# A change to a kernel

A Trainium2 kernel in raw Bass. Each change is traced through the code before it is run; then its result is given, and at the end why.

## The inputs

The reference program's inputs, by name, type and shape:

~~~text
x: float32 [16, 56, 128]
ctx_1024: float32 [16, 1500, 128]
mask_BxSxS2_ik1: int32 [16, 56, 1500]
g_xattn: float32 [2]
g_ffn: float32 [2]
L0_xattn_Wq: float32 [128, 128]
L0_xattn_bq: float32 [128]
L0_xattn_Wk: float32 [128, 128]
L0_xattn_bk: float32 [128]
L0_xattn_Wv: float32 [128, 128]
L0_xattn_bv: float32 [128]
L0_xattn_Wo: float32 [128, 128]
L0_xattn_bo: float32 [128]
L0_ffn_gate_w: float32 [128, 8]
L0_ffn_w1: float32 [8, 128, 512]
L0_ffn_b1: float32 [8, 512]
L0_ffn_w2: float32 [8, 512, 128]
L0_ffn_b2: float32 [8, 128]
L1_xattn_wq_kernel: float32 [128, 128]
L1_xattn_wq_bias: float32 [128]
L1_xattn_wk_kernel: float32 [128, 128]
L1_xattn_wk_bias: float32 [128]
L1_xattn_wv_kernel: float32 [128, 128]
L1_xattn_wv_bias: float32 [128]
L1_xattn_wo_kernel: float32 [128, 128]
L1_xattn_wo_bias: float32 [128]
L1_ffn_gate_W: float32 [128, 8]
L1_ffn_W1: float32 [8, 128, 64]
L1_ffn_b1: float32 [8, 64]
L1_ffn_W2: float32 [8, 64, 128]
L1_ffn_b2: float32 [8, 128]
L1_ffn_Ws1: float32 [128, 64]
L1_ffn_bs1: float32 [64]
L1_ffn_Ws2: float32 [64, 128]
L1_ffn_bs2: float32 [128]
L1_ffn_route_scale: float32 []
~~~

## The kernel

This version passes the check below. Parts that the changes do not touch are left out, as marked.

~~~python
from contextlib import ExitStack
import concourse.bass as bass
from concourse import mybir
ALU = mybir.AluOpType
ACT = mybir.ActivationFunctionType
AX = mybir.AxisListType
F32 = mybir.dt.float32
F16 = mybir.dt.float16
I32 = mybir.dt.int32
LAYERS = 2
B, S, D, S2 = 16, 56, 128, 1500
H = 16
HD = D // H
PAIRS = H // 2
PR = 2 * HD
G = B // 2
T = 2 * S
NB = LAYERS * B
KT, KP = 12, 125
CH, CW = 3, 500
KPC = CW // KP
KW = 128
VW = PR + 2
MASK0 = 3 * PR
SHIFT0 = MASK0 + S
ROWS = SHIFT0 + 2
SHIFT0_L0 = 3 * PR
ROWS_L0 = SHIFT0_L0 + 2
HALF = 64
HP = PAIRS // 2
SHW = CW // 2
RING = 4
NMAX = CH * PAIRS
MAXES_PER_KT = NMAX // KT
E_LAG = 3
AV_LAG = E_LAG + 2
QK_SCALE = 4.0
EXP_SCALE = 1.0 / (QK_SCALE * QK_SCALE * float(HD) ** 0.5)
BIG = 32768.0
EPS = 1e-5
E0, F0C = 8, 4
E1, F1 = 8, 64
NE = 8
COLS = {}
# ... lines 45 to 50 left out
NCOLS = _at
BO, GX, GF, RS, NBC = 0, 2 * D, 2 * D + 2, 2 * D + 4, 2 * D + 5
def has_k(s):
    return -1 <= s <= NB - 2
def has_v(s):
    return 0 <= s <= NB - 1
def has_m(s):
    return 0 <= s <= NB - 1
def has_q(s):
    return s % 2 == 1 and -1 <= s <= NB - 3
def has_a(s):
    return s % 2 == 1 and 3 <= s <= NB + 1
def has_f(s):
    return s % 2 == 0 and 4 <= s <= NB + 2
def has_end(s):
    return s % 2 == 1 and 5 <= s <= NB + 3
def has_mask(s):
    return s == 4 or s % 2 == 0 and B <= s <= NB - 4
def sums_last(s):
    return s == NB + 1
def ends(s):
    return s == NB + 3
def is_batch(n):
    return 0 <= n < NB
def layer_of(n):
    return n // B
def tile_at(kt, lag):
    return (1, kt - lag) if kt >= lag else (2, kt - lag + KT)
def kv_uses(s):
    uses = []
    if has_k(s):
        uses += [(2, "k0", 1), (4, "k1", 1), (6, "k2", 1)]
    if has_v(s):
        first = 7 if has_f(s) else 8
        uses += [(first, "v0", 1), (first + 1, "v1", 1), (10, "v2", 1)]
    return uses
def fh_uses(s):
    uses = []
    if has_q(s):
        uses += [(2, "qT", 2), (3, "q", 2)] if s < 0 else [(4, "qT", 2), (6, "q", 2)]
    if has_a(s):
        uses += [(10, "h0", 1), (11, "h1", 1)]
    if has_f(s) and layer_of(s - 3) == 0:
        uses += [(e - 2, f"h{e}", 1) for e in range(2, 8)]
    return uses
def fy_uses(s):
    uses = []
    if has_m(s - 1):
        uses.append((0, "ct", 1))
    if has_end(s) and not sums_last(s):
        uses += [(1, "y2", 0), (2, "y3", 1), (4, "yb", 1)]
    if is_batch(s - 2):
        uses.append((5, "sum", 1))
    if sums_last(s):
        uses += [(5, "y0", 0), (5, "y1", 1), (6, "yb", 1)]
    if has_a(s):
        uses += [(7, "y", 1)] + [(7, "y2", 0), (7, "y3", 1)] * sums_last(s) + [(9, "xT", 1), (10, "lg", 1)]
    if has_f(s):
        uses.append((7, "gT", 1))
    if has_f(s) and not sums_last(s + 1):
        uses += [(10, "y0", 0), (10, "y1", 1)]
    return sorted(uses, key=lambda u: u[0])
def issued_before(uses, s, kt):
    if kt > 0:
        return [(0, u[1]) for u in uses(s) if u[0] == kt - 1]
    return [(1, u[1]) for u in uses(s - 1) if u[0] == KT - 1]
def experts_of(l, i):
    if l == 0:
        return 2 * i, 2 * i + 1
    e = 4 * (i // 2) + i % 2
    return e, e + 2
def raw_columns(e):
    return slice(F0C * 128 * (e % 7), F0C * 128 * (e % 7 + 1))
def gelu_parts(s):
    return 0 if not has_f(s) else 4 if layer_of(s - 3) == 0 else 2
def columns_of(e):
    return slice(D * (e % 4), D * (e % 4 + 1))
def before(uses, s, freed=False):
    return sum(u[2] if freed else 1 for t in range(-1, s) for u in uses(t))
def upto(uses, s, name, freed=False):
    n = before(uses, s, freed)
    for u in uses(s):
        n += u[2] if freed else 1
        if u[1] == name:
            return n
    raise KeyError((s, name))
def links(s):
# ... lines 138 to 145 left out
        n += 2 + 3 * (layer_of(s - 2) == 0)
    if has_f(s):
        n += 6 + 3 * (layer_of(s - 3) == 1)
    if ends(s):
        n += 4
    return n
def pool_links(s):
    n = 0
    if has_q(s):
        n += 3
    if is_batch(s - 2):
        n += 1
    if has_a(s):
        n += 2
    if has_end(s) and not ends(s):
        n += 3
    return n
def opens_layer(n):
    return n in (B, B + 1)
def b_total(n, c):
    return sum(96 if layer_of(t) == 0 else 80 if opens_layer(t) and c == CH - 1 else 64 for t in range(n + 1))
def q_total(n):
    return sum(96 if layer_of(t) == 0 else 64 if opens_layer(t) else 48 for t in range(n + 1))
def qexp_total(n):
    return sum(32 if layer_of(t) == 0 else 16 for t in range(n % 2, n + 1, 2))
class Step:
    def __init__(self, s):
        self.s = s
    def at(self, f):
        return f(self.s)
STEPS = range(-1, NB + 4)
def run_steps(step):
    for s in STEPS:
        step(Step(s))
def build(nc, x, ctxT, mask, wpack, bqrow, bcast, wo, bvc, w1_0, w2_0, b2_0, w1_1, w2_1, b2_1, ws2, bs1, out):
    with ExitStack() as ctx:
        def sb(name, shape, dt=F32):
            return ctx.enter_context(nc.sbuf_tensor(name, shape, dt))
        def ps(name, shape):
            return ctx.enter_context(nc.psum_tensor(name, shape, F32))
        def sem(name):
            return ctx.enter_context(nc.semaphore(name))
        W = sb("W", [128, NCOLS])
        def w(name):
            a, b = COLS[name]
            return W[:, a:b]
        bq_row = sb("bq_row", [1, LAYERS * D])
        bc = sb("bc", [128, NBC])
        gains = sb("gains", [128, 4])
# ... lines 195 to 211 left out
        X = sb("X", [T, G * D])
        C = sb("C", [128, S2])
# ... lines 214 to 223 left out
        V = sb("V", [128, 2, KT, PAIRS, VW])
        P = sb("P", [128, RING, PAIRS * T])
# ... lines 226 to 247 left out
        ct = sb("ct", [2 * PAIRS, T], F16)
        OM = sb("OM", [128, 2, T])
        rden = sb("rden", [128, T])
        ON = sb("ON", [128, 2, 2, S])
        XF = sb("XF", [T, D])
# ... lines 253 to 265 left out
        HR = sb("HR", [128, E0 * F0C, T])
        w1raw = HR[:, :, :].rearrange("p c t -> p (c t)")
        ysc = sb("ysc", [T, 2, 4, D])
        acc = sb("acc", [T, 2, D])
# ... lines 270 to 306 left out
        fy_ready, fy_free = sem("fy_ready"), sem("fy_free")
# ... lines 308 to 311 left out
        ysum_done = sem("ysum_done")
        gelu_done = sem("gelu_done")
        w1_hi, w1_split = sem("w1_hi"), sem("w1_split")
        x_done = sem("x_done")
        dve_link, pool_link = sem("dve_link"), sem("pool_link")
        stored = sem("stored")
        passed = sem("passed")
        block = ctx.enter_context(nc.Block())
        def apart(eng):
            eng.sem_inc(passed, 1)
        def groups(f):
            return lambda s: sum(f(t) for t in range(-1, s))
        q_count, a_count, f_count, end_count = groups(has_q), groups(has_a), groups(has_f), groups(has_end)
        gelu_count = groups(gelu_parts)
        mask_count = groups(lambda t: has_q(t) and t + 1 >= B)
        def xg(g):
            return X[:, D * (g % G):D * (g % G + 1)]
        maskraw_count = groups(has_mask)
        def queries(eng, n):
            for row, part in ((0, qhi), (PR, qhi), (2 * PR, qlo)):
                if layer_of(n) == 0:
                    for h in range(2):
                        at = HALF * h + row
                        eng.dma_start(qmax[at:at + PR, n % 2, 0:HP, :, :],
                                      part[HALF * h:HALF * (h + 1), n % 2, :, :]).then_inc(qmax_in, 16)
                else:
                    eng.dma_start(qmax[row:row + PR, n % 2, :, :, :], part[:, n % 2, :, :]).then_inc(qmax_in, 16)
            if opens_layer(n):
                eng.dma_start(qmax[MASK0:SHIFT0, n % 2, :, :, :].rearrange("s p j q -> s (p j) q"),
                              pick[:, :].unsqueeze(1).broadcast_to([S, H, S])).then_inc(qmax_in, 16)
        @block.sync
        def _(sp):
            sp.dma_start(W[:, 0:2 * D], wpack[:, 0:2 * D]).then_inc(wk_in, 16)
            sp.dma_start(xg(0), x[0:T, :]).then_inc(x0_in, 16)
            for c in range(CH):
                sp.dma_start(C[:, c * CW:(c + 1) * CW], ctxT[0, :, c * CW:(c + 1) * CW]).then_inc(c0_in[c], 16)
# ... lines 348 to 351 left out
            def late_loads(s):
                if s == 1:
                    sp.wait_ge(init_w, 4)
                    sp.dma_start(b2x[0:NE, 0, :], b2_0).then_inc(f_in, 16)
                    sp.dma_start(b2x[:, 1, :], b2_1).then_inc(f_in, 16)
                    sp.dma_start(ws2b[:, :], ws2).then_inc(f_in, 16)
                    sp.dma_start(bs1b[:, :], bs1).then_inc(f_in, 16)
                    sp.dma_start(maskin[:, :], mask[0]).then_inc(mask_in, 16)
# ... lines 360 to 401 left out
            def step(st):
                s = st.s
                if has_m(s - 1):
                    sp.wait_ge(fy_free, st.at(lambda s: upto(fy_uses, s, "ct", True)))
                    apart(sp)
                    for h in range(2):
# ... lines 408 to 440 left out
                if has_k(s):
                    if s >= 0:
                        key_chunk(st, 1, 0)
                    if has_q(s) and s >= 0:
                        sp.wait_ge(fh_free, st.at(lambda s: upto(fh_uses, s, "q", True)))
                        apart(sp)
                    if s >= 1:
# ... lines 448 to 460 left out
            run_steps(step)
            sp.wait_ge(x_done, 2 * G - 1)
            sp.dma_start(out[0:(G - 1) * T, :].rearrange("(g t) d -> t g d", g=G - 1),
                         X[:, 0:(G - 1) * D].rearrange("t (g d) -> t g d", g=G - 1)).then_inc(stored, 16)
            sp.wait_ge(x_done, 2 * G)
            sp.dma_start(out[(G - 1) * T:, :], X[:, (G - 1) * D:]).then_inc(stored, 16)
            sp.wait_ge(stored, 32)
        @block.gpsimd
        def _(pool):
# ... lines 470 to 489 left out
            def links_before(s):
                return sum(pool_links(t) for t in range(-1, s))
            def low_part(st, c):
                if not has_k(st.s):
                    return
                cols = slice(c * CW, (c + 1) * CW)
                pool.wait_ge(kv_free, st.at(lambda s: upto(kv_uses, s, f"k{c}", True)))
                apart(pool)
                if st.s >= 0:
                    pool.wait_ge(kop_in[c], b_total(st.s, c))
                    apart(pool)
                nc.gpsimd.tensor_copy(khi[:, cols], kfull[:, c, :]).then_inc(khi_done, 1)
                pool.wait_ge(khi_done, st.at(lambda s: CH * (s + 1) + c + 1))
                nc.gpsimd.tensor_tensor(klo[:, cols], kfull[:, c, :], khi[:, cols], ALU.subtract).then_inc(klo_done, 1)
            def expert_low(st, i):
                if st.s in (2, 3):
                    e = 4 * (st.s - 2) + i
                    pool.wait_ge(w1_hi, e + 1)
                    apart(pool)
                    nc.gpsimd.tensor_tensor(w1lo[:, e, :], w1raw[:, raw_columns(e)], w1hi[:, e, :], ALU.subtract
                                            ).then_inc(w1_split, 1)
            def mask_part(st, c):
                if has_q(st.s) and st.s + 1 >= B:
                    cols = slice(c * CW, (c + 1) * CW)
                    pool.wait_ge(kop_in[c], b_total(st.s, c))
                    apart(pool)
                    nc.gpsimd.tensor_copy(maskop[:, cols], maskraw[:, cols]).then_inc(maskop_done, 1)
            def step(st):
                s = st.s
                linked = [0]
                def link(ins):
                    linked[0] += 1
                    ins.then_inc(pool_link, 1)
                    pool.wait_ge(pool_link, links_before(s) + linked[0])
                if has_q(s):
# ... lines 525 to 532 left out
                    if s >= 1:
                        pool.wait_ge(fh_ready, upto(fh_uses, s - 2, "qT"))
                        apart(pool)
                    nc.gpsimd.tensor_scalar(xnq[:, :], xg((s + 1) // 2), mvq[:, 0:1], rkq[:, :],
                                            ALU.subtract, ALU.mult).then_inc(xnq_done, 1)
                low_part(st, 0)
                expert_low(st, 0)
# ... lines 540 to 543 left out
                if is_batch(s - 2):
                    l = layer_of(s - 2)
                    pool.wait_ge(fy_free, upto(fy_uses, s, "sum", True))
                    apart(pool)
                    if s >= 4:
                        pool.wait_ge(fy_ready, upto(fy_uses, s - 2 + (s + 1) % 2, "y"))
                        apart(pool)
                    link(nc.gpsimd.tensor_tensor(OM[:, s % 2, :], OM[:, s % 2, :], rden[:, :], ALU.mult))
                    nc.gpsimd.tensor_tensor(ON[:, :, s % 2, :], OM[:, s % 2, :].rearrange("p (r q) -> p r q", r=2),
                                            bvE[:, l, :].unsqueeze(2).broadcast_to([128, 2, S]),
                                            ALU.add).then_inc(on_done, 1)
                mask_part(st, 2)
                low_part(st, 2)
                expert_low(st, 2)
                expert_low(st, 3)
                if has_a(s):
                    pool.wait_ge(statf_done, a_count(s) + 1)
                    apart(pool)
                    link(nc.gpsimd.tensor_scalar(vef[:, :], mvf[:, 1:2], EPS, None, ALU.add))
                    link(nc.gpsimd.tensor_tensor(rsf[:, :], vef[:, :], mhalf[:, :], ALU.pow))
                    if s >= 5:
                        pool.wait_ge(fy_ready, upto(fy_uses, s - 2, "xT"))
                        apart(pool)
                    nc.gpsimd.tensor_scalar(xnf[:, :], XF[:, :], mvf[:, 0:1], rsf[:, :],
                                            ALU.subtract, ALU.mult).then_inc(xnf_done, 1)
                if has_end(s) and not ends(s):
                    pool.wait_ge(fy_free, upto(fy_uses, s if sums_last(s) else s - 1, "y1", True))
                    apart(pool)
                    y0, y1 = ysc[:, 0, 0:2, :], ysc[:, 1, 0:2, :]
                    link(nc.gpsimd.tensor_tensor(y0, y0, ysc[:, 0, 2:4, :], ALU.add))
                    pool.wait_ge(fy_free, upto(fy_uses, s, "y3", True))
                    apart(pool)
                    link(nc.gpsimd.tensor_tensor(y1, y1, ysc[:, 1, 2:4, :], ALU.add))
                    link(nc.gpsimd.tensor_tensor(y0, y0, y1, ALU.add))
                    nc.gpsimd.tensor_tensor(acc[:, 1, :], ysc[:, 0, 0, :], ysc[:, 0, 1, :], ALU.add).then_inc(ysum_done, 1)
                if has_mask(s):
                    pool.wait_ge(mask_in, 16 * (maskraw_count(s) + 1))
                    apart(pool)
                    nc.gpsimd.tensor_scalar(maskraw[:, :], maskin[:, :], 0, -BIG, ALU.is_equal, ALU.mult
                                            ).then_inc(mask_done, 1)
                assert linked[0] == pool_links(s), (s, linked[0], pool_links(s))
                if s <= NB - 3:
                    for c in range(CH):
                        cols = slice(c * CW, (c + 1) * CW)
                        if c == 0:
                            pool.wait_ge(c_in, st.at(lambda s: 16 * (s + 2)))
                            apart(pool)
                        if s >= 0:
                            pool.wait_ge(kv_ready, st.at(lambda s: upto(kv_uses, s, f"v{c}")))
                            apart(pool)
                        nc.gpsimd.tensor_copy(Chi[:, s % 2, cols], C[:, cols]).then_inc(chi_done, 1)
                        pool.wait_ge(chi_done, st.at(lambda s: CH * (s + 1) + c + 1))
# ... lines 596 to 599 left out
        def _(act):
# ... lines 601 to 616 left out
            def early_loads(s, kt):
                if s == -1 and kt == 5:
                    act.wait_ge(fh_free, upto(fh_uses, s, "q", True))
                    queries(act, 0)
                if s == 0 and kt == 0:
# ... lines 622 to 635 left out
                if s == 0 and kt == 11:
                    act.wait_ge(bc_in, 16)
                    nc.scalar.activation(gains[:, :], bc[:, GX:GX + 4], ACT.Tanh).then_inc(init_a, 1)
            def exps(st, kt, h):
                back, tile = tile_at(kt, E_LAG)
                if not is_batch(st.s - back):
                    return
                slot = tile % RING
                act.wait_ge(st_ready, st.at(lambda s: 2 * (KT * (s - back) + tile) + h + 1))
                if h == 0 and (st.s > back or tile >= RING):
                    act.wait_ge(av_done, st.at(lambda s: KT * (s - back) + tile - RING + 1))
                nc.scalar.activation(P[0:KP, slot, h * 4 * T:(h + 1) * 4 * T], pST[0:KP, h, 0:4 * T], ACT.Exp,
                                     scale=EXP_SCALE).then_inc(exp_done, 1)
            def gelus(s):
                act.wait_ge(fh_free, before(fh_uses, s + 1, True))
                if layer_of(s - 3) == 0:
                    for part in range(4):
                        two = HR[:, 2 * F0C * part:2 * F0C * (part + 1), :]
                        nc.scalar.activation(two, two, ACT.Gelu).then_inc(gelu_done, 1)
                else:
                    nc.scalar.activation(HR[:, 0:4, :], HR[:, 0:4, :], ACT.Gelu).then_inc(gelu_done, 1)
                    nc.scalar.activation(HR[0:F1, 4, :], HR[0:F1, 4, :], ACT.Gelu).then_inc(gelu_done, 1)
            def step(st):
                s = st.s
                def evacuate(kt):
                    for use in [u[1] for u in kv_uses(s) if u[0] == kt]:
                        c = int(use[1])
                        act.wait_ge(kv_ready, st.at(lambda s: upto(kv_uses, s, use)))
                        if use[0] == "k":
                            if s >= 0:
# ... lines 666 to 708 left out
        def _(dve):
# ... lines 710 to 722 left out
            def scaled(name, width):
                a = COLS[name][0]
                return nc.vector.tensor_scalar(W[:, a:a + width], W[:, a:a + width], QK_SCALE, None, ALU.mult)
            def split_weights(l, m, done, n):
                a = COLS[("wk", "wv")[m] + str(l)][0]
                kv, hi, lo = W[:, a:a + D], Whi[:, l, m, :], Wlo[:, l, m, :]
                if l == 0 and m == 0:
                    kv = kv.rearrange("d (r h p) -> d h r p", r=PR, h=2)
                    hi, lo = (x_.rearrange("d (h r p) -> d h r p", r=PR, h=2) for x_ in (hi, lo))
                nc.vector.tensor_copy(hi, kv).then_inc(done, 1)
                dve.wait_ge(done, n + 1)
                nc.vector.tensor_tensor(lo, kv, hi, ALU.subtract).then_inc(done, 1)
# ... lines 735 to 738 left out
            def low_context(c):
                cols = slice(c * CW, (c + 1) * CW)
                dve.wait_ge(init_chi, c + 1)
                nc.vector.tensor_tensor(Clo[:, 0, cols], C[:, cols], Chi[:, 0, cols], ALU.subtract).then_inc(init_clo, 1)
            def key_bias():
                dve.wait_ge(bias_in, 16 * 5)
                nc.vector.tensor_scalar(bkp[:, :], bkp[:, :], QK_SCALE, None, ALU.mult).then_inc(init_b, 1)
            def other_weights():
                dve.wait_ge(w_in, 16)
                scaled("wk1", D).then_inc(init_v, 1)
                scaled("bk1", 1).then_inc(init_v, 1)
                split_weights(0, 1, init_c, 0)
                dve.wait_ge(init_v, 4)
                for m in range(2):
                    split_weights(1, m, init_c, 2 + 2 * m)
            def masks():
                dve.wait_ge(init_p, 13)
                nc.vector.memset(gate[:, NE:NE + 1], 1.0).then_inc(init_l, 1)
                ig = ident[:, :].rearrange("p (g i) -> p g i", g=4)
                for k, (a, b) in enumerate(((0, HD), (HD, PR), (PR, PR + 1), (PR + 1, VW))):
                    nc.vector.tensor_reduce(rowmask[:, k:k + 1], ig[:, :, a:b], AX.XY, ALU.add).then_inc(init_l, 1)
                dve.wait_ge(init_l, 5)
                nc.vector.tensor_tensor(headmask[:, :], rowmask[:, 0:2], rowmask[:, 2:4], ALU.add).then_inc(init_l, 1)
            def output_biases():
                dve.wait_ge(wo_in, 16 * 8)
                dve.wait_ge(init_a, 1)
                dve.wait_ge(init_l, 6)
                for l in range(LAYERS):
                    nc.vector.tensor_scalar(tbo[:, l, :], bc[0:T, BO + l * D:BO + (l + 1) * D], gains[0:T, l:l + 1], None,
                                            ALU.mult).then_inc(init_l, 1)
                dve.wait_ge(init_l, 8)
            def links_before(s):
                return sum(links(t) for t in range(-1, s))
            def step(st):
                s = st.s
                linked = [0]
                def link(ins, alone=False):
                    linked[0] += 1
                    k = linked[0]
                    ins.then_inc(dve_link, 1)
                    dve.wait_ge(dve_link, st.at(lambda s: links_before(s) + k))
                    if alone:
                        apart(dve)
                def ready(sem_, uses, back, name):
                    dve.wait_ge(sem_, st.at(lambda s: upto(uses, s - back, name)))
                def freed(sem_, uses, back, name):
                    dve.wait_ge(sem_, st.at(lambda s: upto(uses, s - back, name, True)))
                def hidden(back, use):
                    e, t = int(use[1]), s - back
                    ready(fh_ready, fh_uses, back, use)
                    if layer_of(t - 2 if has_a(t) else t - 3) == 0:
                        nc.vector.tensor_tensor(
                            HR[:, F0C * e:F0C * (e + 1), :], pFH[:, 0:F0C * T].rearrange("p (c t) -> p c t", c=F0C),
                            w("b1_0")[:, F0C * e:F0C * (e + 1)].unsqueeze(2).broadcast_to([128, F0C, T]),
                            ALU.add).then_inc(fh_free, 1)
                    elif e == 0:
                        nc.vector.tensor_tensor(
                            HR[:, 0:4, :], pFH[:, 0:4 * T].rearrange("p (c t) -> p c t", c=4),
                            w("b1_1").unsqueeze(2).broadcast_to([128, 4, T]), ALU.add).then_inc(fh_free, 1)
                    else:
                        nc.vector.tensor_scalar(HR[0:F1, 4, :], pFH[0:F1, 0:T], bs1b[:, 0:1], None, ALU.add
                                                ).then_inc(fh_free, 1)
                def from_fh(back, use):
                    if use == "qT":
                        ready(fh_ready, fh_uses, back, use)
                        nc.vector.tensor_copy(xnqT[:, :], pFH[:, 0:T]).then_inc(fh_free, 1)
                        nc.vector.tensor_copy(keepT[:, :], pFH[0:1, 128:128 + T]).then_inc(fh_free, 1)
                    elif use == "q":
                        ready(fh_ready, fh_uses, back, use)
                        if s > 0:
                            dve.wait_ge(qmax_in, q_total(s))
                        if s == -1:
                            dve.wait_ge(init_h, 7)
                        q = pFH[:, 0:T].rearrange("p (b q) -> p b q", b=2)
                        own = head_of[:, layer_of(s + 1), :]
                        for j in range(2):
                            link(nc.vector.tensor_scalar(qhi[:, :, j, :], q, own[:, j:j + 1], None, ALU.mult))
                        for j in range(2):
                            nc.vector.scalar_tensor_tensor(out=qlo[:, :, j, :], in0=q, scalar=own[:, j:j + 1],
                                                           in1=qhi[:, :, j, :], op0=ALU.mult, op1=ALU.subtract
                                                           ).then_inc(fh_free, 1)
                    else:
                        hidden(back, use)
                def from_fy(back, use):
                    ready(fy_ready, fy_uses, back, use)
                    l = layer_of(s - back - 2)
                    if use == "ct":
                        if s > 1:
                            dve.wait_ge(shift_in, 32 * (s - 1))
                        nc.vector.tensor_copy(ct[:, :], pFY[0:2 * PAIRS, 0:T // 2].bitcast(F16)).then_inc(fy_free, 1)
                    elif use == "sum":
                        if s > 2:
                            dve.wait_ge(on_done, st.at(lambda s: s - 2))
                        nc.vector.reciprocal(rden[:, :], pFY[:, 0:T]).then_inc(fy_free, 1)
                    elif use == "y":
                        if s >= 5:
                            dve.wait_ge(xnf_done, a_count(s))
                            dve.wait_ge(fy_ready, upto(fy_uses, s - 2, "xT"))
                        nc.vector.scalar_tensor_tensor(out=xnf[:, :], in0=pFY[0:T, 0:D], scalar=gains[0:T, l:l + 1],
                                                       in1=xg((s - back - 3) // 2), op0=ALU.mult, op1=ALU.add
                                                       ).then_inc(fy_free, 1)
                        freed(fy_free, fy_uses, back, use)
                        link(nc.vector.tensor_tensor(XF[:, :], xnf[:, :], tbo[:, l, :], ALU.add))
                        link(nc.vector.bn_stats(stf[:, :], XF[:, :]), alone=True)
                        nc.vector.bn_aggr(mvf[:, :], stf[:, :]).then_inc(statf_done, 1)
                    elif use == "xT":
                        if l == 0:
                            link(nc.vector.tensor_copy(xnfT[:, :], pFY[:, 0:T]))
                            link(nc.vector.tensor_copy(xfhi[:, :], pFY[:, 0:T]))
                            nc.vector.tensor_tensor(xflo[:, :], pFY[:, 0:T], xfhi[:, :], ALU.subtract).then_inc(fy_free, 1)
                        else:
                            nc.vector.tensor_copy(xnfT[:, :], pFY[:, 0:T]).then_inc(fy_free, 1)
                    elif use == "lg":
                        nc.vector.tensor_copy(lg[:, :], pFY[0:T, 0:NE]).then_inc(fy_free, 1)
                        freed(fy_free, fy_uses, back, use)
                        if l == 0:
                            link(nc.vector.tensor_reduce(lmax[:, :], lg[:, :], AX.X, ALU.max))
                        nc.vector.tensor_scalar(lneg[:, :], lmax[:, :] if l == 0 else lg[:, 0:1], -1.0, None,
                                                ALU.mult).then_inc(logit_done, 1)
                    elif use == "gT":
                        nc.vector.tensor_copy(gateT[:, :], pFY[0:NE + 1, 0:T]).then_inc(fy_free, 1)
                    elif use == "yb":
                        l = layer_of(s - 4)
                        nc.vector.scalar_tensor_tensor(out=acc[:, 0, :], in0=pFY[0:T, 0:D], scalar=gains[0:T, 2 + l:3 + l],
                                                       in1=XF[:, :], op0=ALU.mult, op1=ALU.add).then_inc(fy_free, 1)
                    elif use in ("y1", "y3"):
                        k = int(use[1]) // 2
                        nc.vector.tensor_tensor(ysc[:, k, :, :], pFY[0:T, 0:4 * D].rearrange("t (e d) -> t e d", e=4),
                                                gate[:, 4 * k:4 * k + 4].unsqueeze(2).broadcast_to([T, 4, D]),
                                                ALU.mult).then_inc(fy_free, 1)
                def shares(kt):
                    p = ge if layer_of(s - 3) == 0 else gp
                    if kt == 1:
                        dve.wait_ge(gexp_done, a_count(s))
                        if layer_of(s - 3) == 1:
                            link(nc.vector.tensor_scalar(g1[:, :], ge[:, :], 1.0, None, ALU.add))
                            link(nc.vector.reciprocal(g2[:, :], g1[:, :]))
                            link(nc.vector.tensor_scalar(gp[:, :], g2[:, :], bc[0:T, RS:RS + 1], None, ALU.mult))
                    if kt == 2:
                        link(nc.vector.max(out=top[:, :], in_=p[:, :]))
                    if kt == 3:
                        link(nc.vector.memset(top[:, 2:8], -1.0e30))
                        link(nc.vector.match_replace(out=rest[:, :], in_to_replace=top[:, :], in_values=p[:, :], imm_value=0.0))
                    if kt == 4:
                        link(nc.vector.tensor_tensor(gden[:, :], top[:, 0:1], top[:, 1:2], ALU.add))
                        link(nc.vector.tensor_tensor(gsp[:, :], p[:, :], rest[:, :], ALU.subtract))
                    if kt == 5:
                        link(nc.vector.reciprocal(grd[:, :], gden[:, :]))
                        nc.vector.tensor_scalar(gate[:, 0:NE], gsp[:, :], grd[:, :], None, ALU.mult).then_inc(gate_done, 1)
                def largest(m):
                    c, i = divmod(m, PAIRS)
                    p = HP * (1 - m % 2) + i // 2 if layer_of(s) == 0 else i
                    nc.vector.tensor_reduce(mx[:, s % 2, c, p:p + 1], pMX[0:T, m % 2, 0:CW], AX.X, ALU.max
                                            ).then_inc(max_done, 1)
                if s == 3:
                    dve.wait_ge(f_in, 16 * 4)
                for kt in range(KT):
                    if s == 3 and kt == 11:
                        dve.wait_ge(w1_split, E0)
                    if s == 1 and kt == 8:
                        output_biases()
                    if kt == 0 and has_m(s - 1):
                        dve.wait_ge(max_done, st.at(lambda s: NMAX * s))
                        link(nc.vector.tensor_reduce(m8[:, :], mx[:, (s - 1) % 2, :, :].rearrange("t c p -> t p c"), AX.X, ALU.max))
                        if s > 1:
                            dve.wait_ge(fy_ready, st.at(lambda s: upto(fy_uses, s - 1, "ct")))
                        mh = m8[:, :].rearrange("t (h p) -> t h p", h=2)
                        link(nc.vector.tensor_scalar(cc[:, :, 0, :], mh, 1.0 / BIG, None, ALU.mult))
                        nc.vector.scalar_tensor_tensor(out=cc[:, :, 1, :], in0=cc[:, :, 0, :], scalar=-BIG, in1=mh,
                                                       op0=ALU.mult, op1=ALU.add).then_inc(cc_ready, 1)
                    for back, use in issued_before(fy_uses, s, kt):
                        from_fy(back, use)
                    for back, use in issued_before(fh_uses, s, kt):
                        from_fh(back, use)
                    if kt == AV_LAG and is_batch(s - 2):
                        dve.wait_ge(av_done, st.at(lambda s: KT * (s - 1)))
                        if s >= 4:
                            dve.wait_ge(on_done, st.at(lambda s: s - 3))
                        of = pO[:, 0:2 * T].rearrange("p (r j q) -> p j r q", r=2, j=2)
                        om = OM[:, s % 2, :].rearrange("p (r q) -> p r q", r=2)
                        link(nc.vector.tensor_scalar(om, of[:, 0], headmask[:, 0:1], None, ALU.mult))
                        nc.vector.scalar_tensor_tensor(out=om, in0=of[:, 1], scalar=headmask[:, 1:2], in1=om,
                                                       op0=ALU.mult, op1=ALU.add).then_inc(o_free, 1)
                    if has_m(s):
                        m = MAXES_PER_KT * kt
                        dve.wait_ge(mx_ready, st.at(lambda s: NMAX * s + m + 1))
                        largest(m)
                    if has_m(s):
                        m = MAXES_PER_KT * kt + 1
                        dve.wait_ge(mx_ready, st.at(lambda s: NMAX * s + m + 1))
                        largest(m)
                    if has_f(s):
                        shares(kt)
                    if ends(s) and kt == 3:
                        y0, y1 = ysc[:, 0, 0:2, :], ysc[:, 1, 0:2, :]
                        link(nc.vector.tensor_tensor(y0, y0, ysc[:, 0, 2:4, :], ALU.add))
                        link(nc.vector.tensor_tensor(y1, y1, ysc[:, 1, 2:4, :], ALU.add))
                        link(nc.vector.tensor_tensor(y0, y0, y1, ALU.add))
                        link(nc.vector.tensor_tensor(acc[:, 1, :], ysc[:, 0, 0, :], ysc[:, 0, 1, :], ALU.add))
                    if has_end(s) and kt == 11:
                        if not ends(s):
                            dve.wait_ge(ysum_done, end_count(s) + 1)
                        dve.wait_ge(fy_free, upto(fy_uses, s, "yb", True))
                        g = 2 + layer_of(s - 4)
                        nc.vector.scalar_tensor_tensor(out=xg((s - 5) // 2), in0=acc[:, 1, :],
                                                       scalar=gains[0:T, g:g + 1], in1=acc[:, 0, :],
                                                       op0=ALU.mult, op1=ALU.add).then_inc(x_done, 1)
                    if has_q(s) and kt == 1:
                        if s + 1 >= B:
                            dve.wait_ge(x_done, st.at(lambda s: (s + 1 - B) // 2 + 1))
                        if s >= 1:
                            dve.wait_ge(xnq_done, q_count(s))
                        if s == -1:
                            dve.wait_ge(x0_in, 16)
                        if s == 1:
                            dve.wait_ge(x_in, 16)
                        link(nc.vector.bn_stats(stq[:, :], xg((s + 1) // 2)), alone=True)
                        nc.vector.bn_aggr(mvq[:, :], stq[:, :]).then_inc(statq_done, 1)
                    if s == -1 and kt == 1:
# ... lines 958 to 972 left out
        def _(pe):
            pe.wait_ge(init_p, 13)
            def keys_of(tile):
                return slice(tile * KP, min(tile * KP + KW, S2))
            def score_operands(n, tile):
                if n == 0 and tile == 0:
                    pe.wait_ge(init_dma, 64)
                if tile == 0:
                    pe.wait_ge(qexp_in[n % 2], qexp_total(n))
                    pe.wait_ge(shift_in, 32 * (n + 1))
            def score_half(st, kt, h):
                back, tile = tile_at(kt, E_LAG)
                n = st.s - back
                if not is_batch(n):
                    return
                if h == 0:
                    score_operands(n, tile)
                b, keys = n % 2, keys_of(tile)
                if n > 0 or tile > 0:
                    pe.wait_ge(exp_done, 2 * (KT * n + tile) + h - 1)
                for i in range(HP):
                    if layer_of(n) == 0:
                        rows, slot = slice(HALF * h, HALF * h + ROWS_L0), i
                    else:
                        rows, slot = slice(0, ROWS), HP * h + i
                    mm = nc.tensor.matmul(pST[0:keys.stop - keys.start, h, i * T:(i + 1) * T],
                                          kop[rows, b, slot, keys],
                                          qexp[rows, b, slot, :, :].rearrange("r j q -> r (j q)"),
                                          start=True, stop=True)
                mm.then_inc(st_ready, 1)
            def weigh(st, kt):
                back, last = tile_at(kt, AV_LAG)
                if not is_batch(st.s - back) or last % 2 == 0:
                    return
                b = (st.s - back) % 2
                if last == 1:
                    pe.wait_ge(kv_free, st.at(lambda s: upto(kv_uses, s - back, "v2", True)))
                    if st.s > back:
                        pe.wait_ge(o_free, st.at(lambda s: s - back))
                for tile in (last - 1, last):
                    for r in range(2):
                        pe.wait_ge(exp_done, 2 * (KT * (st.s - back) + tile) + r + 1)
                        for g in range(4):
                            p = 4 * r + g
                            mm = nc.tensor.matmul(pO[32 * g:32 * g + VW, r * T:(r + 1) * T],
                                                  V[0:KP, b, tile, p, :], P[0:KP, tile % RING, p * T:(p + 1) * T],
                                                  start=(tile == 0 and r == 0), stop=(tile == KT - 1),
                                                  skip_group_check=True)
                    mm.then_inc(av_done, 1)
            def max_scores(st, m):
                n, b = st.s, st.s % 2
                c, i = divmod(m, PAIRS)
                if m == 0:
                    pe.wait_ge(qmax_in, q_total(n))
                if i == 0:
                    pe.wait_ge(kop_in[c], b_total(n, c))
                if n > 0 or m > 1:
                    pe.wait_ge(max_done, NMAX * n + m - 1)
                if layer_of(n) == 0:
                    h = 1 - m % 2
                    rows, slot = slice(HALF * h, HALF * h + SHIFT0_L0), i // 2
                else:
                    rows, slot = slice(0, SHIFT0), i
                nc.tensor.matmul(pMX[0:T, m % 2, 0:CW], qmax[rows, b, slot, :, :].rearrange("r j q -> r (j q)"),
                                 kop[rows, b, slot, c * CW:(c + 1) * CW], start=True, stop=True).then_inc(mx_ready, 1)
            def step(st):
                s = st.s
# ... lines 1040 to 1047 left out
                def free(sem_, uses, name):
                    first = before(uses, s) == 0 and uses(s)[0][1] == name
                    if not first:
                        def n(s):
                            u = [x for x in uses(s) if x[1] == name][0]
                            return upto(uses, s, name, True) - u[2]
                        pe.wait_ge(sem_, st.at(n))
                def project(kt):
                    for use in [u[1] for u in kv_uses(s) if u[0] == kt]:
                        c = int(use[1])
                        free(kv_free, kv_uses, use)
                        if use[0] == "k":
                            if s == -1:
                                pe.wait_ge(init_k, 2)
                                pe.wait_ge(init_clo, c + 1)
                            else:
                                pe.wait_ge(ctx_split, st.at(lambda s: CH * s + c + 1))
                            b, l, cols = (s + 1) % 2, layer_of(s + 1), slice(c * CW, (c + 1) * CW)
                            for i, (m, x_) in enumerate(((Whi, Chi), (Whi, Clo), (Wlo, Chi))):
                                mm = nc.tensor.matmul(pKV[:, 0:CW], m[:, l, 0, :], x_[:, b, cols],
                                                      start=(i == 0), stop=(i == 2))
                        else:
                            l = layer_of(s)
                            for i in range(KPC):
                                first = (KPC * c + i) * KP
                                rows = min(KW, S2 - first)
                                cols = slice(first, first + rows)
                                for k, (x_, m) in enumerate(((Chi, Whi), (Chi, Wlo), (Clo, Whi))):
                                    mm = nc.tensor.matmul(pKV[0:rows, i * D:(i + 1) * D], x_[:, s % 2, cols], m[:, l, 1, :],
                                                          start=(k == 0), stop=(k == 2))
                        mm.then_inc(kv_ready, 1)
                def early(use):
                    return use in ("y0", "y1") and not sums_last(s)
                def small(use):
                    free(fy_free, fy_uses, use)
                    if use == "sum":
                        pe.wait_ge(o_free, st.at(lambda s: s - 1))
                        mm = nc.tensor.matmul(pFY[:, 0:T], sel[:, :], OM[:, s % 2, :], start=True, stop=True)
                    elif use == "y":
                        pe.wait_ge(on_done, st.at(lambda s: s - 1))
                        l = layer_of(s - 2)
                        for r in range(2):
                            mm = nc.tensor.matmul(pFY[0:T, 0:D], ON[:, r, :, :].rearrange("p b q -> p (b q)"), woE[:, l, r, :],
                                                  start=(r == 0), stop=(r == 1))
                    elif use == "xT":
                        pe.wait_ge(xnf_done, st.at(lambda s: a_count(s) + 1))
                        mm = nc.tensor.transpose(pFY[:, 0:T], xnf[:, :], ident[0:T, 0:T])
                    elif use == "lg":
                        mm = nc.tensor.matmul(pFY[0:T, 0:NE], xnfT[:, :], w(f"gate{layer_of(s - 2)}"),
                                              start=True, stop=True)
                    elif use == "gT":
                        pe.wait_ge(gate_done, st.at(lambda s: f_count(s) + 1))
                        mm = nc.tensor.transpose(pFY[0:NE + 1, 0:T], gate[:, :], ident[0:T, 0:T])
                    elif use == "ct":
                        pe.wait_ge(cc_ready, st.at(lambda s: s))
                        mm = nc.tensor.transpose(pFY[0:2 * PAIRS, 0:T // 2].bitcast(F16),
                                                 cc[:, :, :, :].rearrange("t h i p -> t (h i p)"), ident16[0:T, 0:T])
                    elif use == "yb":
                        l = layer_of(s - 4)
                        if l == 1:
                            nc.tensor.matmul(pFY[0:T, 0:D], HR[0:F1, 4, :], ws2b[:, :], start=True, stop=False)
                        mm = nc.tensor.matmul(pFY[0:T, 0:D], gateT[:, :], b2x[:, l, :], start=(l == 0), stop=True)
                    else:
                        if s == 4 or s == 5:
                            pe.wait_ge(w2_in[int(use[1])], 32)
                        if use == "y0" or use == "y1" and layer_of(s - 3) == 0:
                            pe.wait_ge(gelu_done, gelu_count(s) + (0 if sums_last(s) else 1 + int(use[1])))
                        if use == "y2":
                            pe.wait_ge(gelu_done, gelu_count(s))
                        l = layer_of(s - 4 if s % 2 else s - 3)
                        i = int(use[1])
                        if l == 1 and i % 2:
                            pe.wait_ge(fy_ready, upto(fy_uses, s, f"y{i - 1}"))
                        for e in experts_of(l, i):
                            o = pFY[0:T, columns_of(e)]
                            if l == 0:
                                for c in range(F0C):
                                    mm = nc.tensor.matmul(o, HR[:, F0C * e + c, :], w2a[:, e, c, :],
                                                          start=(c == 0), stop=(c == F0C - 1))
                            else:
                                half = slice(F1 * (e % 2), F1 * (e % 2 + 1))
                                mm = nc.tensor.matmul(o, HR[half, e // 2, :], w2b[half, e // 2, :],
                                                      start=True, stop=True)
                    mm.then_inc(fy_ready, 1)
                for kt in range(KT):
# ... lines 1133 to 1135 left out
                    late = kt in (1, 7)
                    experts = [u[1] for u in fy_uses(s) if u[0] == kt and early(u[1])]
                    if experts:
                        if has_m(s):
                            max_scores(st, m0)
                        weigh(st, kt)
                        project(kt)
                        if has_m(s):
                            max_scores(st, m0 + 1)
                        small("y0")
                        small("y1")
                        score_half(st, kt, 0)
                        score_half(st, kt, 1)
                    elif together:
                        for h in range(2):
                            max_scores(st, m0 + h)
                            score_half(st, kt, h)
                        weigh(st, kt)
                        project(kt)
                    else:
                        if apart_ and not late:
                            max_scores(st, m0)
                        weigh(st, kt)
                        score_half(st, kt, 0)
                        if apart_ and late:
                            max_scores(st, m0)
                        project(kt)
                        if apart_:
                            max_scores(st, m0 + 1)
                        score_half(st, kt, 1)
                    for use in [u[1] for u in fy_uses(s) if u[0] == kt and not early(u[1])]:
                        small(use)
                    for use in [u[1] for u in fh_uses(s) if u[0] == kt]:
                        free(fh_free, fh_uses, use)
                        if use == "qT":
                            pe.wait_ge(xnq_done, st.at(lambda s: q_count(s) + 1))
                            nc.tensor.transpose(pFH[:, 0:T], xnq[:, :], ident[0:T, 0:T])
                            nc.tensor.transpose(pFH[0:1, 128:128 + T], keep[:, :], ident[0:T, 0:T]).then_inc(fh_ready, 1)
                        elif use == "q":
                            l = layer_of(s + 1)
                            wq, bq = w(f"wq{l}"), bq_row[:, l * D:(l + 1) * D]
                            if l == 0:
                                wq = w("wk0")
                            if s == -1:
                                pe.wait_ge(init_q, 1)
                                pe.wait_ge(bias_in, 16 * 5)
                            nc.tensor.matmul(pFH[:, 0:T], wq, xnqT[:, :], start=True, stop=False)
                            nc.tensor.matmul(pFH[:, 0:T], bq, keepT[:, :],
                                             start=False, stop=True).then_inc(fh_ready, 1)
                        else:
                            e = int(use[1:])
# ... lines 1187 to 1204 left out
def kernel(**inputs):
# ... lines 1206 to 1208 left out
    def arr(name):
        return np.asarray(inputs[name])
    def pairs_last(a):
        return a.reshape(a.shape[:-1] + (PAIRS, PR)).swapaxes(-1, -2).reshape(a.shape)
# ... lines 1213 to 1239 left out
    for name, a in arrays.items():
        a = np.ascontiguousarray(a)
        given[f"in_{name}"] = a
        args.append(nc.dram_tensor(f"in_{name}", a.shape, mybir.dt.from_np(a.dtype), kind="ExternalInput").ap())
    args.append(nc.dram_tensor("out_0", (B * S, D), F32, kind="ExternalOutput").ap())
# ... lines 1245 to 1248 left out
~~~

## The check

Each version is built for the chip and then run in the instruction-level simulator with its race detector on. The run must end, and the outputs must be finite and agree with the reference within bounds. A version can fail by a data race, a semaphore race, a deadlock, NaN or inf, wrong values, a read of memory that it has not written, or a refusal by the build. The simulator fills memory that was never written with NaN and refuses most reads of bytes that still belong to an earlier tile.

## Change 1, to the kernel above

~~~diff
--- before.py
+++ after.py
@@ -91,12 +91,12 @@
     if has_a(s):
         uses += [(10, "h0", 1), (11, "h1", 1)]
     if has_f(s) and layer_of(s - 3) == 0:
-        uses += [(e - 2, f"h{e}", 1) for e in range(2, 8)]
+        uses += [(k, f"h{e}", 1) for e, k in zip(range(2, 8), (0, 1, 2, 3, 6, 7))]
     return uses
 def fy_uses(s):
     uses = []
     if has_m(s - 1):
-        uses.append((0, "ct", 1))
+        uses.append((1, "ct", 1))
     if has_end(s) and not sums_last(s):
         uses += [(1, "y2", 0), (2, "y3", 1), (4, "yb", 1)]
     if is_batch(s - 2):
@@ -158,7 +158,7 @@
     if has_a(s):
         n += 2
     if has_end(s) and not ends(s):
-        n += 3
+        n += 4
     return n
 def opens_layer(n):
     return n in (B, B + 1)
@@ -576,6 +576,13 @@
                     link(nc.gpsimd.tensor_tensor(y1, y1, ysc[:, 1, 2:4, :], ALU.add))
                     link(nc.gpsimd.tensor_tensor(y0, y0, y1, ALU.add))
                     nc.gpsimd.tensor_tensor(acc[:, 1, :], ysc[:, 0, 0, :], ysc[:, 0, 1, :], ALU.add).then_inc(ysum_done, 1)
+                    pool.wait_ge(ysum_done, end_count(s) + 1)
+                    apart(pool)
+                    g = 2 + layer_of(s - 4)
+                    link(nc.gpsimd.tensor_scalar(acc[:, 1, :], acc[:, 1, :], gains[0:T, g:g + 1], None, ALU.mult))
+                    pool.wait_ge(fy_free, upto(fy_uses, s, "yb", True))
+                    apart(pool)
+                    nc.gpsimd.tensor_tensor(xg((s - 5) // 2), acc[:, 1, :], acc[:, 0, :], ALU.add).then_inc(x_done, 1)
                 if has_mask(s):
                     pool.wait_ge(mask_in, 16 * (maskraw_count(s) + 1))
                     apart(pool)
@@ -859,10 +866,14 @@
                         nc.vector.tensor_copy(gateT[:, :], pFY[0:NE + 1, 0:T]).then_inc(fy_free, 1)
                     elif use == "yb":
                         l = layer_of(s - 4)
+                        if s >= 7:
+                            dve.wait_ge(x_done, end_count(s))
                         nc.vector.scalar_tensor_tensor(out=acc[:, 0, :], in0=pFY[0:T, 0:D], scalar=gains[0:T, 2 + l:3 + l],
                                                        in1=XF[:, :], op0=ALU.mult, op1=ALU.add).then_inc(fy_free, 1)
                     elif use in ("y1", "y3"):
                         k = int(use[1]) // 2
+                        if k == 0 and end_count(s - back):
+                            dve.wait_ge(ysum_done, end_count(s - back))
                         nc.vector.tensor_tensor(ysc[:, k, :, :], pFY[0:T, 0:4 * D].rearrange("t (e d) -> t e d", e=4),
                                                 gate[:, 4 * k:4 * k + 4].unsqueeze(2).broadcast_to([T, 4, D]),
                                                 ALU.mult).then_inc(fy_free, 1)
@@ -907,7 +918,8 @@
                         nc.vector.scalar_tensor_tensor(out=cc[:, :, 1, :], in0=cc[:, :, 0, :], scalar=-BIG, in1=mh,
                                                        op0=ALU.mult, op1=ALU.add).then_inc(cc_ready, 1)
                     for back, use in issued_before(fy_uses, s, kt):
-                        from_fy(back, use)
+                        if use != "ct":
+                            from_fy(back, use)
                     for back, use in issued_before(fh_uses, s, kt):
                         from_fh(back, use)
                     if kt == AV_LAG and is_batch(s - 2):
@@ -923,6 +935,8 @@
                         m = MAXES_PER_KT * kt
                         dve.wait_ge(mx_ready, st.at(lambda s: NMAX * s + m + 1))
                         largest(m)
+                    if kt == 1 and has_m(s - 1):
+                        from_fy(0, "ct")
                     if has_m(s):
                         m = MAXES_PER_KT * kt + 1
                         dve.wait_ge(mx_ready, st.at(lambda s: NMAX * s + m + 1))
@@ -930,14 +944,13 @@
                     if has_f(s):
                         shares(kt)
                     if ends(s) and kt == 3:
+                        dve.wait_ge(x_done, end_count(s))
                         y0, y1 = ysc[:, 0, 0:2, :], ysc[:, 1, 0:2, :]
                         link(nc.vector.tensor_tensor(y0, y0, ysc[:, 0, 2:4, :], ALU.add))
                         link(nc.vector.tensor_tensor(y1, y1, ysc[:, 1, 2:4, :], ALU.add))
                         link(nc.vector.tensor_tensor(y0, y0, y1, ALU.add))
                         link(nc.vector.tensor_tensor(acc[:, 1, :], ysc[:, 0, 0, :], ysc[:, 0, 1, :], ALU.add))
-                    if has_end(s) and kt == 11:
-                        if not ends(s):
-                            dve.wait_ge(ysum_done, end_count(s) + 1)
+                    if ends(s) and kt == 11:
                         dve.wait_ge(fy_free, upto(fy_uses, s, "yb", True))
                         g = 2 + layer_of(s - 4)
                         nc.vector.scalar_tensor_tensor(out=xg((s - 5) // 2), in0=acc[:, 1, :],
@@ -1150,6 +1163,8 @@
                         for h in range(2):
                             max_scores(st, m0 + h)
                             score_half(st, kt, h)
+                            if kt == 1 and h == 0 and has_m(s - 1):
+                                small("ct")
                         weigh(st, kt)
                         project(kt)
                     else:
@@ -1159,11 +1174,13 @@
                         score_half(st, kt, 0)
                         if apart_ and late:
                             max_scores(st, m0)
+                        if kt == 1 and has_m(s - 1):
+                            small("ct")
                         project(kt)
                         if apart_:
                             max_scores(st, m0 + 1)
                         score_half(st, kt, 1)
-                    for use in [u[1] for u in fy_uses(s) if u[0] == kt and not early(u[1])]:
+                    for use in [u[1] for u in fy_uses(s) if u[0] == kt and u[1] != "ct" and not early(u[1])]:
                         small(use)
                     for use in [u[1] for u in fh_uses(s) if u[0] == kt]:
                         free(fh_free, fh_uses, use)
~~~

### Trace

**1. The hunks.**
- `fh_uses`: h2..h7 move from kt 0..5 to kt 0,1,2,3,6,7 (pFH, HR, fh_ready/fh_free).
- `fy_uses`: ct moves from kt 0 to kt 1 (pFY, fy_ready/fy_free).
- `pool_links`: an end step counts 4, not 3.
- Pool end block: scales `acc[:,1]` by gains, adds `acc[:,0]` into X, increments x_done.
- DVE `yb`: waits x_done for s >= 7. DVE `y1`: waits ysum_done.
- DVE loop: ct is skipped in the list and called at kt 1 after the first `largest`.
- DVE `ends` at kt 3: waits x_done. The kt 11 update stays only for `ends`; its ysum_done wait goes.
- PE: `small("ct")` moves inside kt 1, in two branches, and leaves the generic list.

**2. Link counts.** Pool has link calls y0, y1, y0 and now the tensor_scalar: 4, equal to the new `n += 4`, so the assert holds. The removed DVE update was never a link, so `links` needs no change, and ends keeps `n += 4`.

**3. Counts of x_done.** Ends run at s = 5, 7, ..., 35: 16 = 2G. Pool does 15 (5..33), DVE the last at 35. Could the two engines' increments mix under one wait? DVE at s=35 first waits `x_done, end_count(s)` = 15 and increments only at kt 11. So 15 means Pool's s=33 and 16 means DVE's s=35. SP's waits at 2G-1 and 2G match these.

**4. acc[:,0].** DVE writes it at yb and Pool reads it after `pool.wait_ge(fy_free, upto(fy_uses, s, "yb", True))`. Next write: s=7 waits x_done >= 1, Pool's s=5; s=33 waits 14, s=31; s=35 waits 15, s=33. Is there a cycle? Pool's end at s=5 needs only y3 and yb of s=5, both before DVE reaches step 7. At s=33 the fy order up to y3 is sum, y0, y1, yb, y, y2, y3; Pool waits y1, y3, then yb, all met by DVE kt 8. Closed.

**5. acc[:,1] on Pool.** The tensor_scalar reads what the ysum add wrote, after `pool.wait_ge(ysum_done, end_count(s) + 1)`: at s=5 that is 1. The final add is behind the link's wait. At the next end, ysum overwrites acc[:,1] that the previous add read, and no explicit wait on x_done stands on Pool. Both touch partitions 0:T at the same lanes. The Trainium skill's GPSIMD page says a core starts N+1 once its share of N is finished; its stale case is a read of partitions another core wrote. Here every core meets its own rows, and Pool instructions whose completion is waited for (chi_done, khi_done, pool_link) lie between. At s=35 DVE writes acc[:,1] behind x_done 15.

**6. ysc without the kt 11 ysum wait.** That removed wait protected ysc from the next y1/y3. Now y1 at s=6, kt 11 waits ysum_done >= end_count(6) = 1; s=4 has count 0 and needs none. y3 at s=7, kt 3 comes after that y1. Middle: y1 at s=20 waits 8, and Pool's eighth ysum is at s=19. s=32 has no y1; at s=33, kt 6 y1 waits 14 (s=31), and y3 follows at kt 8. s=34 waits 15 (s=33), and s=35's y3 and in-place adds come later. All ysc readers precede ysum on Pool, so one count covers them.

**7. X and gains.** Pool writes `xg((s-5)//2)`: s=5 gives group 0, last read by DVE's y at s=3, before the fy_free values Pool waits for. Layer 1: s=21 writes slot 0, read by y at s=19. Reads of the new value: bn_stats at s=15 waits x_done >= 1, s=29 waits 8 (s=19). Pool's xnq needs mvq from that bn_aggr; the exact wait lies in omitted lines 525 to 532. Gains are written by ACT at s=0; DVE waits init_a at s=1 kt 8, so Pool inherits that through DVE's fy_free by s=5. All operands are SBUF fp32 of T partitions with a [T,1] scalar, the form already used for rkq, legal on Pool.

**8. Order of fy uses.** In `fy_uses` ct is appended before y2 and the sort is stable, so PE issues ct then y2 at kt 1, as counted. PE's y2 waits for ct freed (its own count is 0). DVE reads ct at kt 1, before the kt 2 list of y2; nothing else from fy lies between, since lg or y1 of step s-1 is taken at kt 11. First use is s=1: `first` is true.

**9. Deadlock around ct.** At kt 1 DVE runs largest(2), then waits for ct, then largest(3). PE `together` branch: max_scores(2), score_half 0, ct, then max_scores(3). Else branch with late: weigh, score_half 0, max_scores(2), ct, project, max_scores(3). In both mx_ready for m=2 is issued ahead of ct, and m=3 needs only largest(1). ct needs cc_ready, produced at DVE kt 0. At s=32 has_m(s) is false, so DVE goes straight to ct and PE's else branch issues it; `together` and `apart_` are set on omitted lines. The experts branch belongs to kt 10 (kt 5 at s=33 is not early). SP gets fy_free of ct after DVE kt 1; its shift data is needed at PE kt 3 through shift_in, which nothing at kt 0 or 1 needs. The ct buffer keeps its `shift_in, 32 * (s - 1)` wait.

**10. The h uses.** Order h2..h7 is unchanged, so counts hold. DVE takes h6 at kt 7 and h7 at kt 8. xnfT and the split copies are rewritten at odd s, kt 10, after these reads. The question is ACT: `gelus` waits all of fh_free for step s. Its call is in omitted lines 666 to 708. PE issues h7 at the end of kt 7, and y0 wants gelu_done at kt 10, so a call after ACT's kt 7 exps and before its kt 10 exps cannot form a cycle; an earlier one might. The printed lines show no such call. HR itself is safe: y2/y3 of the former batch read it before h0 of the next.

**11. Weighing.** Each removed wait has a replacement that counts right at first, middle and last trips. The riskiest new access is Pool's write of X with its read of acc[:,0], closed by the fy_free wait on yb and by DVE's x_done wait before the next yb. The remaining doubt is the unseen place of `gelus`. The forecast is a pass.

Verdict before the run: it passes the check (chance of passing: 82 in 100).

### Result

The version passed the check. It also gave the right result on a Trainium2 chip.

## Why change 1 passed

A near version failed with a data race:

~~~text
RaceCondition: Single-core race (core 0)
WRITE(acc) without proper synchronization with prior op READ(acc) which is Pool instruction #702, but this WRITE is only synchronized with Pool instructions through #700.
Prior Instruction I-3852 :  PL TensorTensor out=[dt.float32@X_set+768:[[1024, 112], [1, 128]]] in=[dt.float32@acc_set+128:[[256, 112], [1, 128]], dt.float32@acc_set:[[256, 112], [1, 128]]] op=AluOpType.add  update:S[x_done]++1
Current Instruction I-9894 : DVE TensorTensor wait:S[dve_link]>=323 out=[dt.float32@acc_set+128:[[256, 112], [1, 128]]] in=[dt.float32@ysc_set:[[1024, 112], [1, 128]], dt.float32@ysc_set+128:[[1024, 112], [1, 128]]] op=AluOpType.add  update:S[dve_link]++1
~~~

From that version to this one:

~~~diff
--- before.py
+++ after.py
@@ -945,4 +945,5 @@
                         shares(kt)
                     if ends(s) and kt == 3:
+                        dve.wait_ge(x_done, end_count(s))
                         y0, y1 = ysc[:, 0, 0:2, :], ysc[:, 1, 0:2, :]
                         link(nc.vector.tensor_tensor(y0, y0, ysc[:, 0, 2:4, :], ALU.add))
~~~

The easiest place to break was DVE's write of `acc[:, 1, :]` at s = 35, kt 3. At s = 33 Pool reads that half in `nc.gpsimd.tensor_tensor(xg((s - 5) // 2), acc[:, 1, :], acc[:, 0, :], ALU.add).then_inc(x_done, 1)`. The two engines are ordered only by semaphores.

The deciding line is `dve.wait_ge(x_done, end_count(s))` under `if ends(s) and kt == 3:`. `end_count(35)` is 15, which Pool's s = 33 add brings.

The near version differs by that line alone. Its message names READ(acc) by Pool #702, an add that increments `x_done` and writes `X_set+768`: slot 768/128 = 6, and (33 - 5)//2 = 14, 14 % 8 = 6. The racing write is DVE's to `acc_set+128`. DVE was synchronized only through #700, likely the fifteenth ysum add, awaited by y1 at s = 34 through `ysum_done`; the tensor_scalar and the X add follow it.

The same wait in `yb` comes too late at s = 35: yb is issued at kt 4 and read at kt 5, after the kt 3 writes. The rule comes from the message, and the skill's overview says engines synchronize only through semaphores. The chip run of the passing version was right; the near version on a chip is not run.

The trace in hindsight. Step 5 decided it: "At s=35 DVE writes acc[:,1] behind x_done 15", with the count from step 3. Step 4 is false in "needs only y3 and yb of s=5": the block first waits `upto(fy_uses, s if sums_last(s) else s - 1, "y1", True)`, so y1 of s = 4 too, freed at kt 11 of that step; no cycle follows. The other counts recompute as stated. Steps 7, 9 and 10 rested partly on left-out lines: the xnq wait, `together` and `apart_`, and the call of `gelus`. The pass settles in the simulator that none of these breaks the run, and that Pool's rewrite of `acc[:, 1, :]` without its own x_done wait is accepted; the chip run gave the right result.

To carry over. When the last operation of a chain moves to another engine, check every later writer of its inputs, the special final step included, for a wait or an explicit drain that covers that operation's completion, such as a wait on its own semaphore. A wait on an earlier link of the chain, or one placed after the write, does not cover it.
